# A change to a kernel

A Trainium2 kernel in raw Bass. Each change is traced through the code before it is run; then its result is given, and at the end why.

## The inputs

From the reference program:

~~~python
kernel_name = 'mk_xattn_ffn_d4_seqx_r8_d4c251'
~~~

The reference program's inputs, by name, type and shape:

~~~text
x: float32 [32, 64, 128]
ctx_768: float32 [32, 64, 96]
mask_BxS_bf1: bool [32, 64]
mask_BxS2_bf1: bool [32, 64]
L0_xattn_Wq: float32 [128, 128]
L0_xattn_bq: float32 [128]
L0_xattn_Wk: float32 [96, 128]
L0_xattn_bk: float32 [128]
L0_xattn_Wv: float32 [96, 128]
L0_xattn_bv: float32 [128]
L0_xattn_Wo: float32 [128, 128]
L0_xattn_bo: float32 [128]
L0_ffn_w1: float32 [512, 128]
L0_ffn_conv_w: float32 [512, 1, 3]
L0_ffn_conv_b: float32 [512]
L0_ffn_w2: float32 [128, 512]
L1_xattn_Wq: float32 [128, 128]
L1_xattn_Wk: float32 [96, 128]
L1_xattn_Wv: float32 [96, 128]
L1_xattn_W_film_in: float32 [128, 256]
L1_xattn_b_film_in: float32 [256]
L1_xattn_W_film_out: float32 [128, 256]
L1_xattn_b_film_out: float32 [256]
L1_xattn_g_norm_in: float32 [128]
L1_xattn_b_norm_in: float32 [128]
L1_xattn_g_norm_out: float32 [128]
L1_xattn_b_norm_out: float32 [128]
L1_xattn_g_ffn: float32 [128]
L1_xattn_b_ffn: float32 [128]
L1_xattn_W1: float32 [128, 512]
L1_xattn_b1: float32 [512]
L1_xattn_W2: float32 [512, 128]
L1_xattn_b2: float32 [128]
L1_xattn_log_dt: float32 [128]
L1_xattn_A_re: float32 [128, 64]
L1_xattn_A_im: float32 [128, 64]
L1_xattn_C_re: float32 [128, 64]
L1_xattn_C_im: float32 [128, 64]
L1_xattn_D_skip: float32 [128]
L1_xattn_mod_gate: float32 []
L1_ffn_gate_w: float32 [128, 8]
L1_ffn_w1: float32 [8, 128, 512]
L1_ffn_b1: float32 [8, 512]
L1_ffn_w2: float32 [8, 512, 128]
L1_ffn_b2: float32 [8, 128]
L2_xattn_W_d2v: float32 [128, 96]
L2_xattn_b_d2v: float32 [128]
L2_xattn_W_img: float32 [128, 128]
L2_xattn_b_img: float32 [128]
L2_xattn_W_txt: float32 [128, 128]
L2_xattn_b_txt: float32 [128]
L2_xattn_W_att0: float32 [64, 128]
L2_xattn_b_att0: float32 [64]
L2_xattn_W_att1: float32 [64, 128]
L2_xattn_b_att1: float32 [64]
L2_xattn_W_f1: float32 [512, 256]
L2_xattn_b_f1: float32 [512]
L2_xattn_W_f2: float32 [128, 512]
L2_xattn_b_f2: float32 [128]
L2_ffn_w_gate: int32 [384, 128]
L2_ffn_w_up: int32 [384, 128]
L2_ffn_w_down: int32 [128, 384]
L3_xattn_w_q: float32 [128, 1024]
L3_xattn_w_k: float32 [96, 1024]
L3_xattn_w_v: float32 [96, 1024]
L3_xattn_w_o: float32 [1024, 128]
L3_xattn_b_o: float32 [128]
L3_ffn_gate_w: float32 [512, 128]
L3_ffn_up_w: float32 [512, 128]
L3_ffn_down_w: float32 [128, 512]
L3_ffn_s_in: float32 [1]
L3_ffn_s_in_down: float32 [1]
~~~

## The kernel

This version passes the check below. Parts that the changes do not touch are left out, as marked.

~~~python
from contextlib import ExitStack
import concourse.bass as bass
from concourse import mybir
import numpy as np
F32 = mybir.dt.float32
BF16 = mybir.dt.bfloat16
I32 = mybir.dt.int32
U8 = mybir.dt.uint8
ALU = mybir.AluOpType
ACT = mybir.ActivationFunctionType
AX = mybir.AxisListType
P = 128
B, S, D, DC = 32, 64, 128, 96
N = B * S
NT = N // P
CH = 512
# ... lines 17 to 21 left out
    out, at = {}, 0
# ... lines 23 to 61 left out
        self.ctxT = self.sb("ctxT", [DC + 1, N])
# ... lines 63 to 65 left out
        self.ident = self.sb("identity", [P, P])
        self.ones = self.sb("ones", [P, P])
# ... lines 68 to 71 left out
        self.rows = self.sb("bias_rows", [1, NROWS])
        self.padded_kernel = self.sb("s4d_padded_kernel", [P, 2 * S])
# ... lines 74 to 93 left out
    def sb(self, name, shape, dt=F32):
        return self.ctx.enter_context(self.nc.sbuf_tensor(name, shape, dt))
    def sem(self, name):
        return self.ctx.enter_context(self.nc.semaphore(name))
    def w(self, pack, name, rows=P):
        a, b = PACKS[pack][0][name]
        return self.pack[pack][0:rows, a:b]
# ... lines 101 to 103 left out
class Scratch:
    def __init__(self, core, stage):
        self.core, self.stage, self.stack, self.sems = core, stage, ExitStack(), []
# ... lines 107 to 113 left out
    def sb(self, name, shape, dt=F32):
        return self.stack.enter_context(self.core.nc.sbuf_tensor(f"{self.stage}_{name}", shape, dt))
    def ps(self, name, shape, dt=F32):
        bank = 2048 // (2 if dt == BF16 else 4)
        n = int(np.prod(shape[1:]))
        flat = self.stack.enter_context(self.core.nc.psum_tensor(f"{self.stage}_{name}", [P, -(-n // bank) * bank], dt))
        view = flat[0:shape[0], 0:n]
        if len(shape) == 2:
            return view
        axes = "abcd"[:len(shape) - 1]
        return view.rearrange(f"p ({' '.join(axes)}) -> p {' '.join(axes)}", **dict(zip(axes, shape[1:])))
# ... lines 125 to 127 left out
    def sems_of(self, names):
        return [self.sem(n) for n in names.split()]
def has(i, ahead, n):
    return not isinstance(i, int) or 0 <= i + ahead < n
def peeled(eng, n, body, last=1):
# ... lines 133 to 137 left out
def wide(ap, shape):
    return ap.broadcast_to(shape)
# ... lines 140 to 185 left out
        sp.dma_start(tile[:], d["rows"][0, a:b].partition_broadcast(P)).then_inc(core.out_bias_loaded, 16)
# ... lines 187 to 195 left out
    for half in range(2):
        sp.dma_start(core.swapped_wo[half * S:(half + 1) * S], d["l3x"][(1 - half) * S:(2 - half) * S, a:b])\
            .then_inc(core.swapped_wo_loaded, 16)
class Named:
    def __init__(self, s, name):
        self.s, self.name = s, name
    def sb(self, name, *a):
        return self.s.sb(f"{self.name}_{name}", *a)
    def sem(self, name):
        return self.s.sem(f"{self.name}_{name}")
    def sems_of(self, names):
        return [self.sem(n) for n in names.split()]
class Normed:
    def __init__(self, core, s, tiles=TC, stream=None):
        self.stream, self.tiles = stream or core.stream, tiles
# ... lines 211 to 218 left out
class NormedOnScalar:
    def __init__(self, core, s, free, tiles=TC, stream=None):
        self.stream, self.tiles, self.free = stream or core.stream, tiles, free
# ... lines 222 to 224 left out
        self.minus_ready, self.xn_ready = s.sem("minus_mean_rstd_ready"), s.sem("xn_ready")
# ... lines 226 to 228 left out
    def on_scalar(self, act, c):
        x = self.stream
        if c == 0:
            act.wait_ge(self.minus_ready, 1)
        elif self.free is not None:
            act.wait_ge(self.free, c)
        for i in range(self.tiles):
            t = c * self.tiles + i
            last = act.activation(self.xn[:, i, :], x.data[:, t, :], ACT.Identity, bias=self.minus[:, t:t + 1],
                                  scale=x.rstd[:, t:t + 1])
        last.then_inc(self.xn_ready, 1)
STORE_STEPS = 4
class TileStore:
    def __init__(self, core, s, sem, stream=None, tiles=1):
        self.stream, self.sem, self.tiles = stream or core.stream, sem, tiles
# ... lines 244 to 263 left out
def token_rstd(core, s, stream=None):
# ... lines 265 to 276 left out
def stage_l0_xattn(core):
    nc = core.nc
    H, DH = 16, 8
    J = H // 2
    HG = H // 2
# ... lines 282 to 284 left out
    with Scratch(core, "l0x") as s:
# ... lines 286 to 288 left out
        qT = s.sb("qT", [P, P])
        kT = s.sb("kT", [P, P])
        groupmask = s.sb("groupmask", [P, HG])
        kspread = s.sb("kspread", [P, 2, HG, S])
        E = [s.sb(f"E{u}", [P, H, S]) for u in range(2)]
# ... lines 294 to 306 left out
        p_scores = s.ps("p_scores", [P, 2, HG, S])
        p_probsT = s.ps("p_probsT", [P, J, P])
        p_v = s.ps("p_v", [P, 2, J * DH])
# ... lines 310 to 322 left out
        with nc.Block() as block:
# ... lines 324 to 327 left out
            def _(pe):
# ... lines 329 to 338 left out
                def queries(t):
                    pe.wait_ge(kT_ready, t + 1)
                    pe.wait_ge(xnT_ready, t + 1)
                    pe.matmul(p_in[:, 1, :], w("Wq"), xnT[:], start=True, stop=True).then_inc(q_done, 1)
# ... lines 343 to 353 left out
                def values(t):
                    if t:
                        pe.wait_ge(v_ready, 2 * t)
                    for b in range(2):
                        for a in range(2):
                            last = pe.matmul(p_v[a * S:(a + 1) * S, b, :],
                                             core.ctxT[0:DC + 1, t * P + b * S:t * P + (b + 1) * S], wv[:, a, :],
                                             start=True, stop=True)
                    last.then_inc(v_done, 1)
# ... lines 363 to 461 left out
            def _(act):
# ... lines 463 to 474 left out
                def queries(t):
                    act.wait_ge(q_done, t + 1)
                    if t:
                        act.wait_ge(scores_done, t)
                    act.activation(qT[:], p_in[:, 1, :], ACT.Identity, bias=w("bq")).then_inc(qT_ready, 1)
# ... lines 480 to 484 left out
                def values(t):
                    act.wait_ge(v_done, t + 1)
                    if t:
                        act.wait_ge(pv_done, t)
                    for a in range(2):
                        rows = slice(a * S, (a + 1) * S)
                        act.copy(cells(t, rows)[:, :, :, a * DH:(a + 1) * DH],
                                 p_v[rows, :, :].rearrange("p b (j d) -> p b j d", d=DH)).then_inc(v_ready, 1)
                def probs(t):
# ... lines 494 to 520 left out
            def _(pool):
# ... lines 522 to 530 left out
                    last = pool.tensor_copy(groupmask[g * S:(g + 1) * S], w("headmask")[g * S:(g + 1) * S, g * HG:(g + 1) * HG])
                last.then_inc(mask_ready, 1)
                pool.wait_ge(mask_ready, 2)
                def spread(t):
                    pool.wait_ge(kT_ready, t + 1)
                    if t:
                        pool.wait_ge(scores_done, t)
                    for b in range(2):
                        pool.tensor_tensor(kspread[:, b, :, :], wide(kT[:, b * S:(b + 1) * S].unsqueeze(1), [P, HG, S]),
                                           wide(groupmask[:].unsqueeze(2), [P, HG, S]), ALU.mult).then_inc(kspread_ready, 1)
# ... lines 541 to 553 left out
class S4dKernel:
# ... lines 555 to 558 left out
        self.core = core
# ... lines 560 to 566 left out
        self.dt_ready, self.angle_ready, self.sines_ready, self.inv_ready, self.vector_steps, self.pool_steps = (
            s.sem(n) for n in ("dt_ready", "angle_ready", "sines_ready", "inv_ready", "vector_steps", "pool_steps"))
    def on_scalar(self, act):
        v = self.v
        act.wait_ge(self.core.pack_loaded["l1s"], 16)
        act.activation(self.dt[:], self.w("log_dt"), ACT.Exp).then_inc(self.dt_ready, 1)
        act.wait_ge(self.angle_ready, 1)
        act.activation(v["sin"], v["r"], ACT.Sin).then_inc(self.sines_ready, 1)
        act.activation(v["half"], v["r"], ACT.Sin, scale=0.5).then_inc(self.sines_ready, 1)
# ... lines 576 to 590 left out
    def on_gpsimd(self, pool):
# ... lines 592 to 594 left out
        def ts(out, a, s1, s2, op0, op1=ALU.bypass):
            st.done(pool.tensor_scalar(out, a, s1, s2, op0, op1))
# ... lines 597 to 658 left out
def stage_l0_ffn(core):
# ... lines 660 to 663 left out
    with Scratch(core, "l0f") as s:
# ... lines 665 to 689 left out
        (wabs_ready, wsum_done, wq_ready, pads_ready, xq_ready, x_turned, xqT_ready, deq1_ready,
         spread1_done, spread1_ready, h_done, hpad_ready, taps_ready, conv_done, g_ready, top_ready, top_turned,
         up2_ready, spread2_done, hq_ready, y_done, up_ready, raised_ready, peak2_ready, scaled, x_done, stats_ready,
         ints_ready, steps_sem) = s.sems_of(
# ... lines 694 to 699 left out
        with nc.Block() as block:
            @block.tensor
            def _(pe):
                pe.wait_ge(wabs_ready, 2)
                pe.matmul(p_y[:, 0, 0:2], core.ones[:], wabs[:], start=True, stop=True).then_inc(wsum_done, 1)
                pe.wait_ge(wq_ready, 2)
                def spread(out, column, done):
                    for i in range(TC):
                        last = pe.matmul(out[:, i, :], wide(column[:, i:i + 1], [P, P]), core.ident[:], start=True, stop=True)
                    last.then_inc(done, 1)
# ... lines 710 to 763 left out
            def _(dve):
                s4d.start_on_vector(dve)
                st = Steps(dve, steps_sem)
# ... lines 767 to 781 left out
                def quantized(c):
                    dve.wait_ge(norm.xn_ready, c + 1)
# ... lines 784 to 820 left out
                def hidden_quantized(c):
                    dve.wait_ge(spread2_done, c + 1)
                    gc = g[c % 2]
                    dve.tensor_tensor(gc[:], gc[:], wide(p_top[:].rearrange("p i n -> p (i n)").unsqueeze(1), [P, K, CH]), ALU.mult)\
# ... lines 825 to 851 left out
            def _(act):
                on_act_rstd(act)
                s4d.on_scalar(act)
# ... lines 855 to 864 left out
                def first(c):
                    act.wait_ge(x_turned, c + 1)
                    act.copy(xqT[:], p_x[:].rearrange("p i n -> p (i n)")).then_inc(xqT_ready, 1)
                    act.wait_ge(spread1_done, c + 1)
                    act.copy(spread1[:], p_spread[:].rearrange("p i n -> p (i n)")).then_inc(spread1_ready, 1)
# ... lines 870 to 874 left out
                norm.on_scalar(act, 0)
# ... lines 876 to 878 left out
                norm.on_scalar(act, 1)
                first(0)
                for c in range(NC):
# ... lines 882 to 887 left out
                    if c + 2 < NC:
                        norm.on_scalar(act, c + 2)
# ... lines 890 to 893 left out
            def _(pool):
# ... lines 895 to 898 left out
                pool.tensor_tensor(taps[:], wide(core.ident[:].unsqueeze(1), [P, K * 3, P]),
                                   wide(w("conv_w").unsqueeze(2), [P, K * 3, P]), ALU.mult).then_inc(taps_ready, 1)
                s4d.on_gpsimd(pool)
UNSEEN = -1e30
TAKEN = -3e38
def stage_l1_attention(core, film_ctxT, mod, film, toeplitz, lags):
    nc = core.nc
    H, DH, TOPK = 4, 32, 32
    ROUNDS = TOPK // 8
    SCALE = DH ** -0.5
    w = lambda name, rows=P: core.w("l1x", name, rows)
    with Scratch(core, "l1a") as s:
        on_act_rstd, on_dve_rstd = token_rstd(core, s)
        xn = s.sb("xn", [P, D])
# ... lines 913 to 939 stand in the diff
        def tiles(eng, body):
            for t in range(NT):
                body(t)
        with nc.Block() as block:
            @block.tensor
            def _(pe):
# ... lines 946 to 1003 stand in the diff
                film.on_tensor(pe, p_film, NT - 1)
            @block.vector
            def _(dve):
                on_dve_rstd(dve)
                st = Steps(dve, steps_sem)
                st.done(dve.tensor_tensor(var2[:], core.rstd[:], core.rstd[:], ALU.mult))
                dve.tensor_tensor(var2[:], var2[:], core.mv[:, :, 1], ALU.mult).then_inc(var2_ready, 1)
                dve.wait_ge(core.masks_loaded, 48)
                st.done(dve.tensor_scalar(unseen[:], core.kv_mask[:], -1.0, -UNSEEN, ALU.add, ALU.mult))
                dve.wait_ge(std2_ready, 1)
                st.done(dve.reciprocal(rstd2[:], std2[:]))
                st.done(dve.tensor_tensor(rstd2[:], rstd2[:], core.rstd[:], ALU.mult))
                for out, rstd in ((minus, core.rstd), (minus2, rstd2)):
                    dve.scalar_tensor_tensor(out[:], core.mv[:, :, 0], -1.0, rstd[:], ALU.mult, ALU.mult).then_inc(minus_ready, 1)
                film.columns_on_vector(dve)
                PRE, PER = st.n, 2 * ROUNDS
                def film_context(t):
                    dve.wait_ge(c_done, t + 1)
                    dve.scalar_tensor_tensor(film_ctxT[:, bass.ts(t, P)], p_c[:], 1.0 / H, core.text_mask[:, bass.ts(t, P)],
                                             ALU.mult, ALU.mult).then_inc(c_ready, 1)
                def body(t):
                    st = Steps(dve, steps_sem, t * PER + PRE)
                    dve.wait_ge(scores_done, t + 1)
                    if has(t, -1):
                        dve.wait_ge(shifted, t)
                    dve.tensor_tensor(score[:], p_scores[:], wide(unseen[:, t, :].unsqueeze(1), [P, H, S]), ALU.add)\
                        .then_inc(score_ready, 1)
                    dve.wait_ge(score_ready, t + 1)
                    for r in range(ROUNDS):
                        src = left if r else score
                        for h in range(H):
                            last = dve.max(best[:, r, h, :], src[:, h, :])
                        if r == 0:
                            last.then_inc(best_ready, 1)
                            dve.wait_ge(best_ready, t + 1)
                        else:
                            st.done(last)
                        for h in range(H):
# ... lines 1042 to 1050 stand in the diff
                    st.done(dve.tensor_reduce(total[:], E[:], AX.X, ALU.add))
# ... lines 1052 to 1057 stand in the diff
                on_act_rstd(act)
                act.wait_ge(var2_ready, 1)
                act.activation(std2[:], var2[:], ACT.Sqrt, bias=core.eps[:, 0:1]).then_inc(std2_ready, 1)
                def normed(t):
                    act.activation(xn[:], core.x[:, t, :], ACT.Identity, bias=minus[:, t:t + 1], scale=core.rstd[:, t:t + 1])\
                        .then_inc(xn_ready, 1)
# ... lines 1064 to 1120 stand in the diff
                        pool.wait_ge(A_turned, t)
                    pool.tensor_tensor(probs[:], E[:], wide(inv[:].unsqueeze(2), [P, H, S]), ALU.mult).then_inc(probs_ready, 1)
                def body(t):
                    if has(t, -1):
                        normalize(t - 1)
# ... lines 1126 to 1143 stand in the diff
            @block.sync
            def _(sp):
                toeplitz.on_sync(sp, lags)
class Film:
    def __init__(self, core, sb, sem, film_ctxT, mod, room):
        self.core, self.film_ctxT, self.mod = core, film_ctxT, mod
        self.w = lambda name: core.w("l1x", name)
        self.columns = sb("film_columns", [P, 6])
        self.diagonals, self.by_token = room[:, 0:4, :], room[:, 4:6, :]
        self.spread = sb("film_spread", [P, 6, P])
        self.weights = sb("film_weights", [P, 2, D])
        self.weights_out = sb("film_weights_out", [P, 2, D])
        (self.columns_ready, self.diagonals_ready, self.spread_done, self.spread_ready, self.weights_ready, self.normed_twice,
         self.film_done, self.by_token_ready, self.modulated) = (
            sem("film_" + n) for n in ("columns_ready diagonals_ready spread_done spread_ready weights_ready normed_twice "
                                       "film_done by_token_ready modulated").split())
    def columns_on_vector(self, dve):
        core, w, c = self.core, self.w, self.columns
# ... lines 1162 to 1168 left out
    def diagonals_on_gpsimd(self, pool):
        w, ident = self.w, self.core.ident
        pool.wait_ge(self.columns_ready, 6)
        pool.tensor_tensor(self.diagonals, wide(ident[:].unsqueeze(1), [P, 4, P]),
                           wide(self.columns[:, 2:6].unsqueeze(2), [P, 4, P]), ALU.mult).then_inc(self.diagonals_ready, 1)
        for n, name in enumerate(("g_in", "b_in")):
            pool.tensor_tensor(self.weights_out[:, n, :], ident[:], wide(w(name), [P, P]), ALU.mult).then_inc(self.diagonals_ready, 1)
    def weights_on_gpsimd(self, pool):
        w, gate = self.w, self.core.w("l1s", "gate")
        pool.wait_ge(self.spread_ready, 2)
        pool.tensor_tensor(self.weights[:], wide(w("film_in")[:, 0:D].unsqueeze(1), [P, 2, D]), self.spread[:, 4:6, :], ALU.mult)\
            .then_inc(self.weights_ready, 1)
        pool.wait_ge(self.weights_ready, 1)
        pool.tensor_tensor(self.weights[:, 1, :], self.weights[:, 1, :], w("film_in")[:, D:2 * D], ALU.add).then_inc(self.weights_ready, 1)
        pool.wait_ge(self.weights_ready, 2)
        pool.tensor_scalar(self.weights[:], self.weights[:], gate, None, ALU.mult).then_inc(self.weights_ready, 1)
        pool.tensor_scalar(self.weights_out[:].rearrange("p n d -> p (n d)"), w("film_out"), gate, None, ALU.mult)\
# ... lines 1186 to 1212 stand in the diff
        pool.tensor_tensor(f, f, self.spread[:, 2:4, :], ALU.add).then_inc(self.modulated, 1)
        pool.wait_ge(self.normed_twice, t + 1)
        pool.wait_ge(self.modulated, 3 * t + 1)
        pool.tensor_tensor(mod[:, t, :], mod[:, t, :], f[:, 0, :], ALU.mult).then_inc(self.modulated, 1)
        pool.wait_ge(self.modulated, 3 * t + 2)
        pool.tensor_tensor(mod[:, t, :], mod[:, t, :], f[:, 1, :], ALU.add).then_inc(self.modulated, 1)
class Toeplitz:
    GROUPS = 4
    def __init__(self, core, sb, sem):
        self.matrix = sb("toeplitz", [P, S, D])
        self.lags = core.nc.dram_tensor("s4d_lags", (2 * S, D), F32, kind="Internal").ap()
        self.turned, self.lags_ready, self.lags_written = (sem("toeplitz_" + n) for n in ("turned", "lags_ready", "lags_written"))
        self.loaded = [sem(f"toeplitz_loaded{g}") for g in range(self.GROUPS)]
    def on_sync(self, sp, lags):
        sp.wait_ge(self.lags_ready, 1)
        sp.dma_start(self.lags, lags).then_inc(self.lags_written, 16)
        sp.wait_ge(self.lags_written, 16)
        for m in range(S):
            src = self.lags[S - m:2 * S - m, :].rearrange("n d -> (n d)").partition_broadcast(2)
            sp.dma_start(self.matrix[m:P:S].rearrange("p n d -> p (n d)"), src).then_inc(self.loaded[m % self.GROUPS], 16)
def stage_l1_mix(core, film, toeplitz, text):
    nc = core.nc
    BLOCK = D // NC
    with Scratch(core, "l1m") as s:
# ... lines 1237 to 1241 left out
        p_film = s.ps("p_film", [P, 2, TC, 2 * D])
        minus_ready, film_done, out_ready, z_ready, z_offset, conv_done, scaled_ready, stored, stats_ready = s.sems_of(
            "minus_ready film_done out_ready z_ready z_offset conv_done scaled_ready stored stats_ready")
        with nc.Block() as block:
            @block.tensor
            def _(pe):
                def film_out(c):
                    if c >= 2:
                        pe.wait_ge(out_ready, 2 * (c - 1))
                    for i in range(TC):
                        t = c * TC + i
                        last = pe.matmul(p_film[:, c % 2, i, :], film.film_ctxT[:, t * P:(t + 1) * P],
                                         film.weights_out[:].rearrange("p n d -> p (n d)"), start=True, stop=True)
                    last.then_inc(film_done, 1)
                def convolved(b):
                    for d in range(b * BLOCK, (b + 1) * BLOCK):
                        for half in range(2):
                            rows = slice(half * S, (half + 1) * S)
                            last = pe.matmul(p_y[rows, d, :], toeplitz.matrix[rows, :, d], film.mod[rows, :, d], start=True, stop=True)
# ... lines 1261 to 1263 left out
                for loaded in toeplitz.loaded:
                    pe.wait_ge(loaded, 16 * S // toeplitz.GROUPS)
# ... lines 1266 to 1270 left out
            def _(act):
                act.wait_ge(minus_ready, 1)
# ... lines 1273 to 1277 left out
            def _(pool):
                for c in range(NC):
                    at = slice(c * TC, (c + 1) * TC)
                    pool.wait_ge(z_ready, c + 1)
                    pool.tensor_tensor(z[:, at, :], z[:, at, :], wide(film.spread[:, 1, :].unsqueeze(1), [P, TC, D]), ALU.add)\
                        .then_inc(z_offset, 1)
            @block.vector
            def _(dve):
                dve.scalar_tensor_tensor(minus[:], core.mv[:, :, 0], -1.0, core.rstd[:], ALU.mult, ALU.mult).then_inc(minus_ready, 1)
                for c in range(NC):
                    at = slice(c * TC, (c + 1) * TC)
                    dve.wait_ge(film_done, c + 1)
                    dve.tensor_tensor(scale_out[:, at, :], p_film[:, c % 2, :, 0:D], wide(film.spread[:, 0, :].unsqueeze(1), [P, TC, D]),
                                      ALU.add).then_inc(out_ready, 1)
                    dve.wait_ge(z_offset, c + 1)
                    dve.tensor_tensor(z[:, at, :], z[:, at, :], p_film[:, c % 2, :, D:2 * D], ALU.add).then_inc(out_ready, 1)
                for b in range(NC):
                    ds = slice(b * BLOCK, (b + 1) * BLOCK)
# ... lines 1296 to 1310 left out
def stage_l1_ffn(core, text, moe):
# ... lines 1312 to 1314 left out
    with Scratch(core, "l1f") as s:
# ... lines 1316 to 1322 left out
        xn_ready, x_turned, hT_ready, h_done, g_ready, y_done, stored = s.sems_of(
            "xn_ready x_turned hT_ready h_done g_ready y_done stored")
        store = TileStore(core, s, stored, text, TC)
        moe.tables(s)
        level2 = TernaryWeights(core, s, s.ps("bank", [P, CH]))
        with nc.Block() as block:
# ... lines 1329 to 1336 left out
            def _(pe):
                pe.wait_ge(core.rows_loaded, 16)
                moe.on_tensor(pe)
                def turn(c):
                    pe.wait_ge(xn_ready, c + 1)
                    for i in range(TC):
                        last = pe.transpose(p_x[:, i, :], norm.xn[:, i, :], core.ident[:])
# ... lines 1344 to 1380 left out
            def _(dve):
                on_dve_rstd(dve)
                def body(c):
                    if has(c, 1, NC):
                        dve.wait_ge(x_turned, c + 1)
                        norm(dve, c + 1).then_inc(xn_ready, 1)
# ... lines 1387 to 1390 left out
                norm(dve, 0).then_inc(xn_ready, 1)
# ... lines 1392 to 1394 left out
    with Scratch(core, "l1o") as s:
# ... lines 1396 to 1400 left out
        rows_done, rows_ready, xn_ready, xb_ready, scaled_ready, stored = s.sems_of(
            "rows_done rows_ready xn_ready xb_ready scaled_ready stored")
        store = TileStore(core, s, stored, tiles=TC)
        with nc.Block() as block:
# ... lines 1405 to 1412 left out
            def _(pool):
                def chunk(c):
# ... lines 1415 to 1418 left out
                    pool.wait_ge(xn_ready, c + 1)
                    pool.tensor_tensor(scaled[:], norm.xn[:], wide(gain[:].unsqueeze(1), [P, TC, D]), ALU.mult).then_inc(scaled_ready, 1)
# ... lines 1421 to 1425 left out
            def _(dve):
# ... lines 1427 to 1430 left out
                def body(c):
                    dve.wait_ge(xb_ready, c + 1)
                    dve.wait_ge(scaled_ready, c + 1)
                    if has(c, 1, NC):
                        norm(dve, c + 1).then_inc(xn_ready, 1)
                    store(dve, c, lambda out: dve.tensor_tensor(out, xb[:], scaled[:], ALU.add))
                norm(dve, 0).then_inc(xn_ready, 1)
                peeled(dve, NC, body)
def stage_l1_xattn(core, moe):
    nc = core.nc
    with ExitStack() as stack:
        sb = lambda name, shape: stack.enter_context(nc.sbuf_tensor(f"l1_{name}", shape, F32))
        text = Stream(sb, "text")
        with ExitStack() as inner:
            held = lambda name, shape: inner.enter_context(nc.sbuf_tensor(f"l1_{name}", shape, F32))
            film_ctxT, mod = held("film_ctxT", [P, N]), held("mod", [P, NT, D])
            film, toeplitz = Film(core, held, core.sem, film_ctxT, mod, text.data[:, 0:6, :]), Toeplitz(core, held, core.sem)
# ... lines 1448 to 1450 left out
class Dispatch:
# ... lines 1452 to 1455 left out
        self.core, self.E = core, E
        self.lower, self.before = sb("lower", [P, P]), sb("before", [P, NT, E])
        self.same, self.incl, self.base = sb("same", [P, E]), sb("incl", [E, E]), sb("base", [E, NT, E])
# ... lines 1459 to 1464 left out
    def tables(self, s):
        self.p_count = s.ps("p_count", [P, 41])
        self.blank = s.sb("blank", [P, self.TILES, self.WIDTH])
        self.same_ready, self.blanked, self.drawn, self.counted, self.read = s.sems_of("same_ready blanked drawn counted read")
    def on_gpsimd(self, pool):
        core, E = self.core, self.E
        pool.memset(self.blank[:], 0.0).then_inc(self.blanked, 1)
        above = dict(fill=0.0, base=0, channel_multiplier=-1, compare_op=ALU.is_gt)
        pool.affine_select(out=self.lower[:], in_=core.ones[:], pattern=[[1, P]], **above).then_inc(self.drawn, 1)
# ... lines 1474 to 1478 left out
    def on_tensor(self, pe):
        core = self.core
        pe.wait_ge(self.drawn, 1)
        pe.matmul(self.p_count[:, 0:40], core.ones[:], self.lower[:, 0:40], start=True, stop=True)
        pe.matmul(self.p_count[:, 40:41], self.lower[:], core.ones[:, 0:1], start=True, stop=True).then_inc(self.counted, 1)
    def on_vector(self, dve):
        core, E = self.core, self.E
# ... lines 1486 to 1504 left out
def stage_l1_experts(core, moe, images):
    nc = core.nc
    E, K, J = 8, 4, moe.TILES
# ... lines 1508 to 1511 left out
    with ExitStack() as stack:
        def kept(name, shape, dt=F32):
            return stack.enter_context(nc.sbuf_tensor(f"l1g_{name}", shape, dt))
        rows = kept("rows", [P, NT, 2, moe.WIDTH])
# ... lines 1516 to 1644 left out
        with Scratch(core, "l1gb") as s:
# ... lines 1646 to 1654 left out
            p_c = p_x[0][0:E, :].rearrange("p (i n) -> p i n", n=P)
# ... lines 1656 to 1668 left out
            with nc.Block() as block:
                @block.sync
                def _(sp):
                    def weights(j):
# ... lines 1673 to 1771 left out
                def _(act):
                    def weights(c):
# ... lines 1774 to 1838 left out
class TernaryWeights:
    def __init__(self, core, s, bank):
        self.core, self.bank, s = core, bank, Named(s, "ternary")
        self.w = lambda name: core.w("l2x", name)
        self.sums, self.over, self.under = (s.sb(n, [P, 7]) for n in ("sums", "over", "under"))
        self.negative = s.sb("negative", [P, 1024])
        self.sums_ready, self.sums_done, self.sums_read, self.rows_done, self.steps = (
            s.sem(n) for n in ("sums_ready", "sums_done", "sums_read", "rows_done", "steps"))
    def on_tensor(self, pe, slot):
        core = self.core
        if slot == 1:
            pe.wait_ge(self.sums_ready, 7)
            pe.matmul(self.bank[:, 0:7], core.ones[:], self.sums[:], start=True, stop=True).then_inc(self.sums_done, 1)
        if slot == 2:
            pe.wait_ge(self.sums_read, 1)
            for a, name in enumerate(("l2_att0", "l2_att1", "l2_f2")):
                last = pe.matmul(self.bank[:, a * D:(a + 1) * D], core.ones_row[:], core.row(name), start=True, stop=True)
            last.then_inc(self.rows_done, 1)
# ... lines 1857 to 1863 left out
        core = self.core
# ... lines 1865 to 1891 left out
class GlobalScale:
    def __init__(self, core, s, bank=None, peaks=None):
        self.core = core
        self.peaks = s.sb("peaks", [P, P]) if peaks is None else peaks
        self.one = s.sb("peak", [1, 1])
        bank = s.ps("p_peaks", [P, CH]) if bank is None else bank
        self.p_row, self.p_all = bank[:, 0:P], bank[:, P:P + 1]
        self.peaks_ready, self.row_done, self.one_ready, self.all_done = s.sems_of("peaks_ready row_done one_ready all_done")
    def on_tensor(self, pe, n):
        core = self.core
        pe.wait_ge(self.peaks_ready, n + 1)
        pe.transpose(self.p_row[:], self.peaks[:], core.ident[:]).then_inc(self.row_done, 1)
        pe.wait_ge(self.one_ready, n + 1)
        pe.matmul(self.p_all[:], core.ones_row[:], self.one[:], start=True, stop=True).then_inc(self.all_done, 1)
# ... lines 1906 to 1911 left out
class Images:
    def __init__(self, core, sb):
        self.core = core
# ... lines 1915 to 1929 left out
    def on_tensor(self, pe, part):
        wq = self.core.ternary
        if part == 0:
            self.gs.on_tensor(pe, 0)
            pe.wait_ge(self.ctxq_ready, 1)
            for c in range(2):
                pe.matmul(self.p_mm[c][:], wq[D2V][0:DC, :], self.ctxq[0:DC, c * CH:(c + 1) * CH], start=True, stop=True)\
                    .then_inc(self.vis_done, 1)
            for c in range(2, NC):
                pe.wait_ge(self.vis_ready, c - 1)
                pe.matmul(self.p_mm[c % 2][:], wq[D2V][0:DC, :], self.ctxq[0:DC, c * CH:(c + 1) * CH], start=True, stop=True)\
                    .then_inc(self.vis_done, 1)
        if part == 1:
            self.gs.on_tensor(pe, 1)
            pe.wait_ge(self.visq_ready, 1)
            pe.wait_ge(self.vis_ready, NC)
            for c in range(NC):
                if c >= 2:
                    pe.wait_ge(self.img_ready, c - 1)
                pe.matmul(self.p_mm[c % 2][:], wq[IMG][:], self.visq[:, c * CH:(c + 1) * CH], start=True, stop=True)\
                    .then_inc(self.img_done, 1)
        if part == 2:
            self.gs.on_tensor(pe, 2)
    def on_scalar(self, act, part):
        which, done, ready, out, bias = ((("vis", self.vis_done, self.vis_ready, self.vis, "b_d2v"),
                                          ("img", self.img_done, self.img_ready, self.img, "b_img"))[part])
        act.wait_ge(self.deq_ready, part + 1)
        if part == 1:
            act.wait_ge(self.visq_ready, 1)
        for c in range(NC):
            act.wait_ge(done, c + 1)
            act.activation(out[:, c * CH:(c + 1) * CH], self.p_mm[c % 2][:], ACT.Identity, bias=self.w(bias),
                           scale=self.deq[which][:, 0:1]).then_inc(ready, 1)
# ... lines 1963 to 1966 left out
        core, gs, wmean, deq = self.core, self.gs, self.core.ternary_mean, self.deq
# ... lines 1968 to 1998 left out
def stage_l2_xattn(core, images):
    nc = core.nc
    w = lambda name, rows=P: core.w("l2x", name, rows)
    with ExitStack() as stack:
# ... lines 2003 to 2012 left out
        with Scratch(core, "l2a") as s:
# ... lines 2014 to 2020 left out
            steps_sem, xn_ready, k_done, k_ready, xq_ready, x_turned, xqT_ready, zeroed = s.sems_of(
# ... lines 2022 to 2084 left out
        with Scratch(core, "l2b") as s:
# ... lines 2086 to 2088 left out
            E = [s.sb(f"E{u}", [P, TC, 2, S]) for u in range(PAIR)]
# ... lines 2090 to 2098 left out
            def steps(body):
# ... lines 2100 to 2208 left out
        with Scratch(core, "l2c") as s:
# ... lines 2210 to 2217 left out
            steps_sem, zeroed, fq_ready, deq_ready, h_done, h_ready, hr_ready, hq_ready, xb_ready, y_done, stored = s.sems_of(
# ... lines 2219 to 2301 left out
def stage_l2_ffn(core):
    nc = core.nc
    F, K = 384, 3
    with Scratch(core, "l2f") as s:
# ... lines 2306 to 2312 left out
        w_ready, xn_ready, x_turned, xnT_ready, gate_done, g_ready, up_done, h_ready, y_done, stored = s.sems_of(
# ... lines 2314 to 2377 left out
def stage_l3_xattn(core):
    nc = core.nc
    H, DH = 16, 64
    J = H // 2
# ... lines 2382 to 2384 left out
    with Scratch(core, "l3x") as s:
        on_act_rstd, on_dve_rstd = token_rstd(core, s)
        xn, xnT = s.sb("xn", [P, D]), s.sb("xnT", [P, P])
        qT = s.sb("qT", [P, J, P])
        kT = [s.sb(f"kT{u}", [P, J, P]) for u in range(2)]
# ... lines 2390 to 2408 left out
        with nc.Block() as block:
            @block.tensor
            def _(pe):
# ... lines 2412 to 2425 left out
                def queries(t):
                    pe.wait_ge(xnT_ready, t + 1)
                    for half in range(2):
                        pe.wait_ge(kT_ready, 2 * t + 1 + half)
                        for j in range(half * HALF, (half + 1) * HALF):
                            last = pe.matmul(p_qk[:, j, :], w("Wq")[:, j * P:(j + 1) * P], xnT[:], start=True, stop=True)
                        last.then_inc(q_done, 1)
# ... lines 2433 to 2443 left out
                def values(t):
                    if t:
                        pe.wait_ge(oT_ready, t)
                    for b in range(2):
                        for a in range(2):
                            last = pe.matmul(p_o[a * S:(a + 1) * S, b, :, :], core.ctxT[0:DC, t * P + b * S:t * P + (b + 1) * S],
                                             wv[:, a, :], start=True, stop=True)
                    last.then_inc(v_done, 1)
# ... lines 2452 to 2461 left out
                def heads(t):
                    pe.wait_ge(v_ready, t + 1)
                    pe.wait_ge(PT_ready, 2 * t + 2)
                    for j in range(J):
                        for b in range(2):
                            for a in range(2):
                                rows, half = slice(a * S, (a + 1) * S), a ^ b
# ... lines 2469 to 2500 left out
            def _(act):
# ... lines 2502 to 2512 left out
                def queries(t):
                    if t:
                        act.wait_ge(s_done, t)
                    for half in range(2):
                        js = slice(half * HALF, (half + 1) * HALF)
                        act.wait_ge(q_done, 2 * t + 1 + half)
                        act.copy(qT[:, js, :], p_qk[:, js, :]).then_inc(qT_ready, 1)
# ... lines 2520 to 2522 left out
                def values(t):
                    act.wait_ge(v_done, t + 1)
                    if t:
                        act.wait_ge(pv_done, t)
                    act.copy(v[:], p_o[:]).then_inc(v_ready, 1)
                def probs(t):
# ... lines 2529 to 2564 left out
            def _(dve):
# ... lines 2566 to 2587 left out
                def probs(t):
# ... lines 2589 to 2676 left out
class Fp4Weights:
# ... lines 2678 to 2680 left out
        self.core, self.bank, s = core, bank, Named(s, "fp4w")
# ... lines 2682 to 2686 left out
        self.row, self.tmp = s.sb("row", [3, P]), s.sb("tmp", [P, 3])
# ... lines 2688 to 2694 left out
    def on_tensor(self, pe, slot):
        core = self.core
        if slot == 1:
            pe.wait_ge(self.peaks_ready, 3)
            pe.transpose(self.bank[:, 0:P], self.peaks[:], core.ident[:]).then_inc(self.peak_done, 1)
        if slot == 2:
            pe.wait_ge(self.row_ready, 1)
            pe.matmul(self.bank[:, 0:3], self.row[:], core.ident[0:3, 0:3], start=True, stop=True).then_inc(self.all_done, 1)
# ... lines 2703 to 2708 left out
        core, NAMES, sw, alpha = self.core, self.NAMES, self.core.fp4_scale, self.core.fp4_alpha
# ... lines 2710 to 2754 left out
        self.steps, self.split_done, self.added, self.rounded = (
            s.sem(f"{name}_{x}") for x in ("steps", "split_done", "added", "rounded"))
# ... lines 2757 to 2782 left out
        for at in self.pieces:
            pool.tensor_tensor(self.a[:, at], self.a[:, at], self.big[:, at], ALU.add).then_inc(self.added, 1)
        for n, at in enumerate(self.pieces):
# ... lines 2786 to 2965 left out
        core = Core(nc, ctx, dram)
# ... lines 2967 to 2993 left out
def lay_out(inputs):
    i = {name: np.asarray(a) for name, a in inputs.items()}
    of = lambda layer: (lambda name: i[f"{layer}_{name}"])
    packs = {}
    m = of("L0_xattn")
    rows = [even_odd(m("bv")[None], 8), m("bo")[None]]
# ... lines 3000 to 3044 left out
~~~

## The check

Each version is built for the chip and then run in the instruction-level simulator with its race detector on. The run must end, and the outputs must be finite and agree with the reference within bounds. A version can fail by a data race, a semaphore race, a deadlock, NaN or inf, wrong values, a read of memory that it has not written, or a refusal by the build. The simulator fills memory that was never written with NaN and refuses most reads of bytes that still belong to an earlier tile. The race detector takes semaphore waits and drains, with what follows from them, as order. Queue order serves between TensorE's matmuls and transposes, except in the row-tile case below; on another engine it does not order a compute instruction's write after an earlier compute instruction's read, whatever the distance. It also counts as data races, when nothing orders them, two engines on one PSUM bank and 32-partition quadrant, reads included; two matmuls from different row tiles of one tiling mode into one bank and quadrant; and two Pool instructions in which different Q7 cores both read or both write the same 16 partitions, the cores being counted from each operand's start partition. A wait on an engine's compute instruction covers its earlier compute instructions. Most reads of SBUF or PSUM bytes last written under another tensor's name are refused, padding included.

## Change 1, to the kernel above

~~~diff
--- before.py
+++ after.py
@@ -913,27 +913,24 @@
         rstd2, std2, var2 = s.sb("rstd2", [P, NT]), s.sb("std2", [P, NT]), s.sb("var2", [P, NT])
         unseen = s.sb("unseen", [P, NT, S])
         xnT, qT, kT = s.sb("xnT", [P, P]), s.sb("qT", [P, P]), s.sb("kT", [P, P])
-        kspread = s.sb("kspread", [P, 2, H, S])
-        ctile = s.sb("ctile", [DC, P])
-        v = s.sb("v", [S, 2, D])
+        v = s.sb("v", [P, D])
         score, left, E, probs = (s.sb(n, [P, H, S]) for n in ("score", "left", "E", "probs"))
         best = s.sb("best", [P, ROUNDS, H, 8])
         total, inv = s.sb("total", [P, H]), s.sb("inv", [P, H])
-        AT = s.sb("AT", [S, P])
+        AT = s.sb("AT", [P, P])
         minus, minus2 = s.sb("minus", [P, NT]), s.sb("minus2", [P, NT])
         p_front = s.ps("p_front", [P, 4, P])
-        p_k = s.ps("p_k", [P, P])
-        p_scores = s.ps("p_scores", [P, H, S])
-        p_v = s.ps("p_v", [S, 2, D])
-        p_at = s.ps("p_at", [S, P])
+        p_scores = s.ps("p_scores", [P, H, CH])[:, :, 0:S]
+        p_weigh = s.ps("p_weigh", [P, D + S])
+        p_v, p_at = p_weigh[:, 0:D], p_weigh[:, D:D + S]
         p_c = s.ps("p_c", [P, P])
-        p_film = s.ps("p_film", [P, 2, CH])
-        (var2_ready, std2_ready, xn_ready, xn_turned, xnT_ready, q_done, k_done, qT_ready, kT_ready, kspread_ready,
-         scores_done, score_ready, best_ready, shifted, exp_done, taken_ready, inv_ready, probs_ready, minus_ready, A_turned, AT_ready,
-         ctile_ready, v_done, v_ready, c_done, c_ready, steps_sem) = s.sems_of(
-            "var2_ready std2_ready xn_ready xn_turned xnT_ready q_done k_done qT_ready kT_ready kspread_ready "
-            "scores_done score_ready best_ready shifted exp_done taken_ready inv_ready probs_ready minus_ready A_turned AT_ready "
-            "ctile_ready v_done v_ready c_done c_ready steps")
+        p_film = s.ps("p_film", [P, CH])
+        (var2_ready, std2_ready, xn_ready, xn_turned, xnT_ready, q_done, qT_ready, kT_ready,
+         scores_done, score_ready, best_ready, shifted, exp_done, taken_ready, inv_ready, probs_ready, minus_ready, A_turned, AT_blank, AT_ready,
+         v_ready, c_done, c_ready, steps_sem) = s.sems_of(
+            "var2_ready std2_ready xn_ready xn_turned xnT_ready q_done qT_ready kT_ready "
+            "scores_done score_ready best_ready shifted exp_done taken_ready inv_ready probs_ready minus_ready A_turned AT_blank AT_ready "
+            "v_ready c_done c_ready steps")
         film.c_ready = c_ready
         def has(t, ahead):
             return not isinstance(t, int) or 0 <= t + ahead < NT
@@ -946,58 +943,58 @@
                 pe.wait_ge(core.pack_loaded["l1x"], 16)
                 def keys_input(t):
                     if has(t, -1):
-                        pe.wait_ge(kT_ready, t)
-                    pe.matmul(p_k[:], w("Wk", DC), core.ctxT[0:DC, bass.ts(t, P)], start=True, stop=True).then_inc(k_done, 1)
+                        pe.wait_ge(qT_ready, t)
+                    pe.matmul(p_front[:, 1, :], w("Wk", DC), core.ctxT[0:DC, bass.ts(t, P)], start=True, stop=True)
                     pe.wait_ge(xn_ready, t + 1)
-                    if has(t, -1):
-                        pe.wait_ge(qT_ready, t)
                     pe.transpose(p_front[:, 0, :], xn[:], core.ident[:]).then_inc(xn_turned, 1)
                 def queries_scores(t):
+                    pe.wait_ge(kT_ready, t + 1)
                     pe.wait_ge(xnT_ready, t + 1)
                     pe.matmul(p_front[:, 2, :], w("Wq"), xnT[:], start=True, stop=True).then_inc(q_done, 1)
                     if has(t, -1):
                         pe.wait_ge(score_ready, t)
                     pe.wait_ge(qT_ready, t + 1)
-                    pe.wait_ge(kspread_ready, 2 * t + 2)
                     for b in range(2):
-                        last = pe.matmul(p_scores[b * S:(b + 1) * S, :, :], qT[:, b * S:(b + 1) * S], kspread[:, b, :, :],
-                                         start=True, stop=True)
+                        of = slice(b * S, (b + 1) * S)
+                        for h in range(H):
+                            rows = slice(h * DH, (h + 1) * DH)
+                            last = pe.matmul(p_scores[of, h, :], qT[rows, of], kT[rows, of], start=True, stop=True)
                     last.then_inc(scores_done, 1)
                 def values(t):
-                    pe.wait_ge(ctile_ready, t + 1)
-                    for b in range(2):
-                        last = pe.matmul(p_v[:, b, :], ctile[:, b * S:(b + 1) * S], w("Wv", DC), start=True, stop=True)
-                    last.then_inc(v_done, 1)
+                    if has(t, -1):
+                        pe.wait_ge(AT_ready, t)
+                        pe.wait_ge(v_ready, t)
+                    pe.matmul(p_v, core.ctxT[0:DC, bass.ts(t, P)], w("Wv", DC), start=True, stop=True)
                 def weigh(t):
                     pe.wait_ge(probs_ready, t + 1)
                     for h in range(H):
-                        last = pe.matmul(p_at[:], probs[:, h, :], core.ident[:], start=(h == 0), stop=(h == H - 1))
+                        for b in range(2):
+                            of = slice(b * S, (b + 1) * S)
+                            last = pe.matmul(p_at[of, :], probs[of, h, :], core.ident[of, of], start=(h == 0), stop=(h == H - 1),
+                                             skip_group_check=True)
                     last.then_inc(A_turned, 1)
                     if has(t, -1):
                         pe.wait_ge(c_ready, t)
                     pe.wait_ge(AT_ready, t + 1)
                     pe.wait_ge(v_ready, t + 1)
-                    for b in range(2):
-                        last = pe.matmul(p_c[:, b * S:(b + 1) * S], v[:, b, :], AT[:, b * S:(b + 1) * S], start=True, stop=True)
-                    last.then_inc(c_done, 1)
+                    pe.matmul(p_c[:], v[:], AT[:], start=True, stop=True).then_inc(c_done, 1)
                 def body(t):
                     if has(t, 1):
                         keys_input(t + 1)
-                    if has(t, -1):
-                        values(t - 1)
-                    if has(t, 1):
                         queries_scores(t + 1)
-                    if has(t, -1):
-                        weigh(t - 1)
                     if t == 0:
                         pe.wait_ge(toeplitz.lags_ready, 1)
                         film.spread_on_tensor(pe, p_film)
-                    if has(t, -2):
-                        film.on_tensor(pe, p_film, t - 2)
-                pe.transpose(p_film[:, 1, 0:D], core.padded_kernel[:], core.ident[:]).then_inc(toeplitz.turned, 1)
+                    if has(t, -3):
+                        film.on_tensor(pe, p_film, t - 3)
+                    if has(t, -1):
+                        values(t - 1)
+                        weigh(t - 1)
+                pe.transpose(p_film[:, 0:D], core.padded_kernel[:], core.ident[:]).then_inc(toeplitz.turned, 1)
                 keys_input(0)
                 queries_scores(0)
                 tiles(pe, body)
+                film.on_tensor(pe, p_film, NT - 3)
                 values(NT - 1)
                 film.on_tensor(pe, p_film, NT - 2)
                 weigh(NT - 1)
@@ -1042,9 +1039,9 @@
                             last = dve.match_replace(left[:, h, :], best[:, r, h, :], src[:, h, :], TAKEN)
                         if r < ROUNDS - 1:
                             st.done(last)
+                        if r == 1 and has(t, -2):
+                            film_context(t - 2)
                     last.then_inc(taken_ready, 1)
-                    if has(t, -1):
-                        film_context(t - 1)
                     dve.wait_ge(exp_done, t + 1)
                     dve.wait_ge(taken_ready, t + 1)
                     st.done(dve.scalar_tensor_tensor(E[:], left[:], TAKEN, E[:], ALU.is_equal, ALU.mult))
@@ -1052,6 +1049,7 @@
                     assert st.n == PER
                     dve.reciprocal(inv[:], total[:]).then_inc(inv_ready, 1)
                 tiles(dve, body)
+                film_context(NT - 2)
                 film_context(NT - 1)
             @block.scalar
             def _(act):
@@ -1064,57 +1062,51 @@
                     act.activation(mod[:, t, :], core.x[:, t, :], ACT.Identity, bias=minus2[:, t:t + 1], scale=rstd2[:, t:t + 1])\
                         .then_inc(film.normed_twice, 1)
                 def keys_input(t):
-                    act.wait_ge(k_done, t + 1)
-                    act.copy(kT[:], p_k[:]).then_inc(kT_ready, 1)
                     act.wait_ge(xn_turned, t + 1)
+                    if has(t, -1):
+                        act.wait_ge(scores_done, t)
+                    act.copy(kT[:], p_front[:, 1, :]).then_inc(kT_ready, 1)
                     act.copy(xnT[:], p_front[:, 0, :]).then_inc(xnT_ready, 1)
                 def queries(t):
                     act.wait_ge(q_done, t + 1)
                     act.copy(qT[:], p_front[:, 2, :]).then_inc(qT_ready, 1)
-                def values(t):
-                    act.wait_ge(v_done, t + 1)
-                    act.copy(v[:], p_v[:]).then_inc(v_ready, 1)
-                def mean_probs(t):
+                def weighing(t):
                     act.wait_ge(A_turned, t + 1)
-                    act.copy(AT[:], p_at[:]).then_inc(AT_ready, 1)
+                    if t == 0:
+                        act.wait_ge(AT_blank, 1)
+                    for b in range(2):
+                        of = slice(b * S, (b + 1) * S)
+                        last = act.copy(AT[of, of], p_at[of, :])
+                    last.then_inc(AT_ready, 1)
+                    act.copy(v[:], p_v).then_inc(v_ready, 1)
                 def body(t):
                     if has(t, 1):
                         keys_input(t + 1)
+                        queries(t + 1)
                     if has(t, 2):
                         normed(t + 2)
-                    if has(t, -1):
-                        values(t - 1)
-                    if has(t, 1):
-                        queries(t + 1)
                     act.wait_ge(shifted, t + 1)
                     act.activation(E[:], E[:], ACT.Exp, scale=SCALE).then_inc(exp_done, 1)
-                    if has(t, -1):
-                        mean_probs(t - 1)
                     if t == 0:
                         film.spread_on_scalar(act, p_film)
-                    if has(t, -2):
-                        film.on_scalar(act, p_film, t - 2)
+                    if has(t, -3):
+                        film.on_scalar(act, p_film, t - 3)
+                    if has(t, -1):
+                        weighing(t - 1)
                 act.wait_ge(minus_ready, 2)
                 normed(0)
                 keys_input(0)
                 normed(1)
                 queries(0)
                 act.wait_ge(toeplitz.turned, 1)
-                act.copy(lags, p_film[:, 1, 0:D]).then_inc(toeplitz.lags_ready, 1)
+                act.copy(lags, p_film[:, 0:D]).then_inc(toeplitz.lags_ready, 1)
                 tiles(act, body)
-                values(NT - 1)
+                film.on_scalar(act, p_film, NT - 3)
                 film.on_scalar(act, p_film, NT - 2)
-                mean_probs(NT - 1)
+                weighing(NT - 1)
                 film.on_scalar(act, p_film, NT - 1)
             @block.gpsimd
             def _(pool):
-                def spread(t):
-                    pool.wait_ge(kT_ready, t + 1)
-                    if has(t, -1):
-                        pool.wait_ge(scores_done, t)
-                    for b in range(2):
-                        pool.tensor_tensor(kspread[:, b, :, :], wide(kT[:, b * S:(b + 1) * S].unsqueeze(1), [P, H, S]),
-                                           wide(w("headmask").unsqueeze(2), [P, H, S]), ALU.mult).then_inc(kspread_ready, 1)
                 def normalize(t):
                     pool.wait_ge(inv_ready, t + 1)
                     if has(t, -1):
@@ -1126,18 +1118,14 @@
                         pool.wait_ge(probs_ready, t)
                     pool.wait_ge(best_ready, t + 1)
                     pool.tensor_tensor(E[:], score[:], wide(best[:, 0, :, 0:1], [P, H, S]), ALU.subtract).then_inc(shifted, 1)
-                    if has(t, 1):
-                        spread(t + 1)
-                    if has(t, -1):
-                        pool.wait_ge(v_done, t)
-                    pool.tensor_copy(ctile[:], core.ctxT[0:DC, bass.ts(t, P)]).then_inc(ctile_ready, 1)
                     if t == 1:
                         film.weights_on_gpsimd(pool)
-                    if has(t, -2):
-                        film.modulate_on_gpsimd(pool, t - 2)
-                spread(0)
+                    if has(t, -3):
+                        film.modulate_on_gpsimd(pool, t - 3)
+                pool.memset(AT[:], 0.0).then_inc(AT_blank, 1)
                 film.diagonals_on_gpsimd(pool)
                 tiles(pool, body)
+                film.modulate_on_gpsimd(pool, NT - 3)
                 normalize(NT - 1)
                 film.modulate_on_gpsimd(pool, NT - 2)
                 film.modulate_on_gpsimd(pool, NT - 1)
@@ -1186,27 +1174,28 @@
             .then_inc(self.weights_ready, 1)
     def spread_on_tensor(self, pe, p_film):
         pe.wait_ge(self.diagonals_ready, 3)
-        pe.matmul(p_film[:, 0, :], self.core.ones[:], self.diagonals.rearrange("p n d -> p (n d)"), start=True, stop=True)\
+        pe.matmul(p_film[:], self.core.ones[:], self.diagonals.rearrange("p n d -> p (n d)"), start=True, stop=True)\
             .then_inc(self.spread_done, 1)
-        pe.matmul(p_film[:, 1, 0:2 * D], self.core.ones[:], self.weights_out[:].rearrange("p n d -> p (n d)"), start=True, stop=True)\
+        pe.wait_ge(self.spread_ready, 1)
+        pe.matmul(p_film[:, 0:2 * D], self.core.ones[:], self.weights_out[:].rearrange("p n d -> p (n d)"), start=True, stop=True)\
             .then_inc(self.spread_done, 1)
     def spread_on_scalar(self, act, p_film):
         for half, (a, b) in enumerate(((0, 4), (4, 6))):
             act.wait_ge(self.spread_done, half + 1)
-            act.copy(self.spread[:, a:b, :].rearrange("p n d -> p (n d)"), p_film[:, half, 0:(b - a) * D]).then_inc(self.spread_ready, 1)
+            act.copy(self.spread[:, a:b, :].rearrange("p n d -> p (n d)"), p_film[:, 0:(b - a) * D]).then_inc(self.spread_ready, 1)
     def on_tensor(self, pe, p_film, t):
         if t == 0:
             pe.wait_ge(self.weights_ready, 4)
-        if t >= 2:
-            pe.wait_ge(self.by_token_ready, t - 1)
+        if t:
+            pe.wait_ge(self.by_token_ready, t)
         pe.wait_ge(self.c_ready, t + 1)
-        pe.matmul(p_film[:, t % 2, 0:2 * D], self.film_ctxT[:, t * P:(t + 1) * P], self.weights[:].rearrange("p n d -> p (n d)"),
+        pe.matmul(p_film[:, 0:2 * D], self.film_ctxT[:, t * P:(t + 1) * P], self.weights[:].rearrange("p n d -> p (n d)"),
                   start=True, stop=True).then_inc(self.film_done, 1)
     def on_scalar(self, act, p_film, t):
         if t:
             act.wait_ge(self.modulated, 3 * t)
         act.wait_ge(self.film_done, t + 1)
-        act.copy(self.by_token.rearrange("p n d -> p (n d)"), p_film[:, t % 2, 0:2 * D]).then_inc(self.by_token_ready, 1)
+        act.copy(self.by_token.rearrange("p n d -> p (n d)"), p_film[:, 0:2 * D]).then_inc(self.by_token_ready, 1)
     def modulate_on_gpsimd(self, pool, t):
         mod, f = self.mod, self.by_token
         pool.wait_ge(self.by_token_ready, t + 1)
~~~

### Trace

1. Hunks in order.
- Allocations: `kspread`, `ctile`, `p_k` go. `v` and `AT` become [128,128]. `p_scores` takes four banks, one per head. `p_v` and `p_at` share one bank, `p_weigh`. `p_film` shrinks to one bank. `k_done`, `v_done`, `kspread_ready`, `ctile_ready` go; `AT_blank` is new.
- PE: keys go to `p_front[:, 1, :]`; scores become eight K=32 matmuls; values become one matmul with no increment; `weigh` becomes eight 64×64 matmuls plus one; film lags by 3.
- DVE: `film_context(t - 2)` moves into round 1; the tail gains NT-2.
- ACT: `keys_input` reads both `p_front` slices; `weighing` replaces `values` and `mean_probs`; film lags by 3.
- Pool: `spread` and the `ctile` copy go; `memset(AT)` is added.
- Film: every use lands in one bank, with new waits.

2. PSUM space. `p_front` 512 fp32 = 1 bank, `p_scores` 4×512 = 4, `p_weigh` 192 → 1, `p_c` 1, `p_film` 1: 8 of 8 banks. The old version had 1+1+1+1+1+1+2 = 8. The allocations in `token_rstd` are left out. The printed total fits exactly.

3. Bank `p_front`: do PE and ACT meet? PE keys(t) waits `qT_ready >= t`, ACT's last read for tile t-1. ACT reads slices 1 and 0 after `xn_turned >= t+1`, whose transpose follows the key matmul. The Trainium skill, "PSUM — Partial Sum Buffer", states that matmuls start and complete in program order. The query matmul waits `kT_ready` and `xnT_ready` at t+1, and ACT reads slice 2 after `q_done`. The accesses alternate. The `qT` rewrite follows `act.wait_ge(scores_done, t)`, as does the `kT` rewrite. `xnT(t)` follows `xn_turned >= t+1`, which covers query matmul t-1.

4. `xn` after the reorder. normed(t+2) follows keys_input(t+1), which waited `xn_turned >= t+2`, the transpose that read the old `xn`. normed(1) follows keys_input(0) likewise.

5. Scores. Rows h·32..h·32+32 of `qT` and `kT` give row tiles 0, 32, 64, 96; each head writes its own bank. For one bank h, b=0 and b=1 use the same row tile and write partitions 0–63 and 64–127. Different row tiles never share a bank. Both operands start at the same partition, a multiple of 32, which the Trainium skill, "TensorE: Matmul & The Clock Gate", lists as the allowed tile positions. `pe.wait_ge(score_ready, t)` orders the rewrite after DVE's read, and DVE reads after `scores_done`.

6. `weigh` matmuls. `probs[of, h, :]` is [64,64] at partition 0 or 64, `ident[of, of]` starts at the same partition, and the output `p_at[of, :]` lies on partitions `of`. Row tile 0 writes quadrants 0–1 and row tile 64 writes quadrants 2–3 of one bank, so no quadrant is shared. The b=1 `start` clears bits only in quadrants 2–3, leaving group b=0 intact. The earlier `p_v` write is complete data; the clear touches bits only. The result is p_at[b·64+k, q] = Σ_h probs[b·64+q, h, k].

7. Is the `p_v` matmul ordered against the `p_at` matmuls? It has K=96 from partition 0, a full-row tile, and writes all four quadrants; no wait separates it from `weigh`'s first matmul, whose wait `probs_ready` does not cover it. The bytes differ: columns 0–127 against 128–191. The detector's bank rule names row tiles of one tiling mode; a 96-row, 128-column matmul and a 64×64 matmul are in different modes, so queue order is what serves. This is the tightest place on PE.

8. Bank `p_weigh` between engines. ACT reads `p_at` and `p_v` after `A_turned >= t+1`, which covers values(t). PE values(t) waits `AT_ready >= t` and `v_ready >= t`; `weigh(t)` follows on the queue. At the tail, values(15) waits for weighing(14), issued in ACT body(15).

9. `AT` and `v` rewrites. ACT weighing(t) follows `A_turned >= t+1`, an instruction later than the `p_c` matmul of t-1, so both reads are covered. Off-diagonal blocks come from `pool.memset(AT[:], 0.0)`, waited by `AT_blank` at t=0 and passed to PE through `AT_ready`. p_c[d, b·64+q] = Σ_k v[b·64+k, d]·p_at[b·64+k, q], the old value.

10. `p_c`. `pe.wait_ge(c_ready, t)` precedes the write; `dve.wait_ge(c_done, t + 1)` precedes the read. DVE runs film_context(0..13) in bodies 2..15, then 14 and 15: sixteen increments. The condition needs r == 1, present with ROUNDS = 4, and `st.n` is untouched.

11. Bank `p_film`. The transpose is read by ACT, which raises `lags_ready`; PE body(0) waits it. The first spread is copied, `spread_ready >= 1` gates the second. on_tensor(0) waits `weights_ready >= 4`; Pool's first such instruction waited `spread_ready >= 2`, which is ACT's second copy. Later writes wait `by_token_ready >= t`. Indices 0..12 run in bodies 3..15, then 13, 14, 15 on PE, ACT and Pool.

12. Deadlock, first trips. PE body(0): keys(1) needs `xn_ready` 2, issued in ACT's prologue; scores(1) need `score_ready` 1 from DVE body(0), which needs only scores(0). ACT body(0): keys(1), queries(1), normed(2), then `shifted` 1 from Pool body(0), then the spreads, matching PE. PE body(1): keys(2), scores(2) need `score_ready` 2; DVE finishes body(0) with `exp_done` 1. weigh(0) needs `probs_ready` 1 (Pool body(1) after `inv_ready` 1) and `AT_ready` 1, at the end of ACT body(1), after `shifted` 2 from Pool body(1). All precede their waits.

13. Middle trip, t=5. DVE body(5) round 1 needs `c_done` 4, weigh(3) in PE body(4). That needs ACT weighing(3) in body(4), behind on_scalar(1), needing `modulated` 3 from Pool body(3) and `film_done` 2, needing `c_ready` 2 from DVE body(3). weigh(3) also waits `c_ready` 3 from DVE body(4). PE body(5) needs `score_ready` 5... precisely, scores(6) wait `score_ready` 6, the start of DVE body(5), before round 1. Pool normalize(4) waits `A_turned` 4 and `inv_ready` 5; both come from trip 4. Every wait points backward.

14. Tail. PE on_tensor(13) needs `c_ready` 14 (DVE body 15, after weigh(13)). on_tensor(14) needs film_context(14), after weigh(14) in body(15), and `by_token_ready` 14. ACT on_scalar(14) needs `modulated` 42; Pool modulate(13) precedes normalize(15). weigh(15) gets `probs_ready` 16, then weighing(15). on_scalar(15) needs `modulated` 45, after normalize(15). It drains.

15. Removed waits. Pool's `scores_done` and `kT_ready` waits moved to ACT and PE. `score` rewrites keep `shifted`; `probs` keeps `A_turned`. `mod` tiles are disjoint and `normed_twice` grows monotonically from one engine. Each semaphore keeps a single incrementing engine. The values rest on `headmask` selecting rows h·32..h·32+32; its layout is left out, and DH = 32 with H = 4 matches.

16. Weighing. No printed line leaves a cross-engine pair unordered, and no cycle appears. The riskiest new access is PE's rewrite of the shared `p_weigh` bank, closed against ACT by `pe.wait_ge(AT_ready, t)` and `pe.wait_ge(v_ready, t)`; the residual risks are the queue-only order of step 7 and a build objection to the tiled matmuls. The forecast is a pass.

Verdict before the run: it passes the check (chance of passing: 62 in 100).

### Result

The version passed the check.

## Why change 1 passed

A near version failed with a data race:

~~~text
PsumBankConflict: PSUM bank conflict (core 0): PE WRITE(l1a_p_c) and the earlier PE WRITE(l1a_p_c) both use PSUM bank 6, partitions 0-31, and nothing orders them: the earlier instruction is PE instruction #943 and engine PE is only synchronized with PE instructions through #942. PSUM collision: two Tensor Engine matmuls from different row tiles (stationary operands at SBUF partitions 0 and 64, tiling mode 64x128) write the same PSUM bank quadrant (partitions 0-127 and 0-127) without ordering. The PE array runs different row tiles of one tiling mode concurrently; on trn2 this is NRT error 1004 (PSUM_COLLISION) at 4 or more fp32 columns per matmul and silently wrong sums at 1-2 columns.
[cut]
~~~

From that version to this one (the hunks that bear on the fault; one other is left out):

~~~diff
--- before.py
+++ after.py
@@ -918,5 +918,5 @@
         best = s.sb("best", [P, ROUNDS, H, 8])
         total, inv = s.sb("total", [P, H]), s.sb("inv", [P, H])
-        AT = s.sb("AT", [P, S])
+        AT = s.sb("AT", [P, P])
         minus, minus2 = s.sb("minus", [P, NT]), s.sb("minus2", [P, NT])
         p_front = s.ps("p_front", [P, 4, P])
@@ -978,8 +978,5 @@
                     pe.wait_ge(AT_ready, t + 1)
                     pe.wait_ge(v_ready, t + 1)
-                    for b in range(2):
-                        of = slice(b * S, (b + 1) * S)
-                        last = pe.matmul(p_c[:, of], v[of, :], AT[of, :], start=True, stop=True)
-                    last.then_inc(c_done, 1)
+                    pe.matmul(p_c[:], v[:], AT[:], start=True, stop=True).then_inc(c_done, 1)
                 def body(t):
                     if has(t, 1):
@@ -1076,5 +1073,10 @@
                 def weighing(t):
                     act.wait_ge(A_turned, t + 1)
-                    act.copy(AT[:], p_at).then_inc(AT_ready, 1)
+                    if t == 0:
+                        act.wait_ge(AT_blank, 1)
+                    for b in range(2):
+                        of = slice(b * S, (b + 1) * S)
+                        last = act.copy(AT[of, of], p_at[of, :])
+                    last.then_inc(AT_ready, 1)
                     act.copy(v[:], p_v).then_inc(v_ready, 1)
                 def body(t):
@@ -1121,4 +1123,5 @@
                     if has(t, -3):
                         film.modulate_on_gpsimd(pool, t - 3)
+                pool.memset(AT[:], 0.0).then_inc(AT_blank, 1)
                 film.diagonals_on_gpsimd(pool)
                 tiles(pool, body)
~~~

The tightest place is the write of `p_c`. The change packs both sequences into `v` of 128 partitions. The near version kept the two-matmul loop, `pe.matmul(p_c[:, of], v[of, :], AT[of, :], ...)`. Its stationary operands start at partitions 0 and 64, and both outputs span partitions 0-127 of one bank. These are the PE writes that the message names: both into `l1a_p_c`, stationary operands at partitions 0 and 64, tiling mode 64x128, bank 6.

The rule comes from the message and from the Trainium skill, "PSUM — Partial Sum Buffer": row tiles of one tiling mode run concurrently, so writes to one bank and quadrant that nothing orders collide even on disjoint columns. The original kernel had the same loop, protected because `v[:, b, :]` started at partition 0 for both b, one row tile under queue order.

This version issues one 128-row matmul, `pe.matmul(p_c[:], v[:], AT[:], ...)`. The value holds because `AT` is block-diagonal: `pool.memset(AT[:], 0.0)`, waited by `AT_blank`, and `act.copy(AT[of, of], p_at[of, :])` fills only the diagonal blocks.

The other tiled matmuls escape the rule: scores give each head its own bank, and `p_at[of, :]` uses disjoint quadrants. The message counts per quadrant, while the AWS tiling guide quoted on that page bars row tiles from the same bank altogether. `p_at` on a chip is not run.

The trace in hindsight. Steps 5, 6 and 9 decided it: the row-tile rule was tested on scores and `p_at`, and the zeroed `AT` shown to keep the old value. The trace never stated that the single `p_c` matmul is what avoids the collision, and step 16 ranked `p_weigh` riskiest instead. The pass settles, for the checker only, step 7's queue order, the build of the tiled matmuls and the 8 of 8 banks. Step 6 omitted the skill page's stricter per-bank wording. Steps 2 (`token_rstd`) and 15 (`headmask`) rested on left-out lines, and step 7 on a guess about tiling modes.

To carry over. When a change moves matmul operands to partition slices starting at 32, 64 or 96, list for every such matmul its stationary start partition and its output bank and quadrants. Two row tiles of one tiling mode in one bank and quadrant are not ordered by the queue, even on disjoint columns.
